# A change to a kernel

A Trainium2 kernel in raw Bass. Each change is traced through the code before it is run; then its result is given, and at the end why.

## The inputs

The reference program's inputs, by name, type and shape:

~~~text
x: float32 [8, 512, 256]
ctx_512: float32 [8, 1601, 128]
g_xattn: float32 [1]
g_ffn: float32 [1]
L0_xattn_Wk: float32 [256, 256]
L0_xattn_bk: float32 [256]
L0_xattn_Wq: float32 [256, 256]
L0_xattn_bq: float32 [256]
L0_xattn_Wv: float32 [256, 256]
L0_xattn_bv: float32 [256]
L0_xattn_Wck: float32 [128, 256]
L0_xattn_bck: float32 [256]
L0_xattn_Wcq: float32 [256, 256]
L0_xattn_bcq: float32 [256]
L0_xattn_Wcv: float32 [128, 256]
L0_xattn_bcv: float32 [256]
L0_xattn_Wp: float32 [256, 256]
L0_xattn_bp: float32 [256]
L0_ffn_router_W: float32 [2, 256, 6]
L0_ffn_router_b: float32 [2, 6]
L0_ffn_gate_bias: float32 [2, 6]
L0_ffn_exp_Wup: float32 [6, 256, 256]
L0_ffn_exp_bup: float32 [6, 256]
L0_ffn_exp_Wg: float32 [6, 256, 256]
L0_ffn_exp_bg: float32 [6, 256]
L0_ffn_exp_Wdown: float32 [6, 256, 256]
L0_ffn_exp_bdown: float32 [6, 256]
L0_ffn_share_Wup: float32 [256, 512]
L0_ffn_share_bup: float32 [512]
L0_ffn_share_Wg: float32 [256, 256]
L0_ffn_share_bg: float32 [256]
L0_ffn_share_Wdown: float32 [256, 256]
L0_ffn_share_bdown: float32 [256]
L0_ffn_norm_w: float32 [2, 256]
~~~

## The kernel

This version passes the check below. Parts that the changes do not touch are left out, as marked.

~~~python
from contextlib import ExitStack
import numpy as np
import concourse.bass as bass
import concourse.mybir as mybir
from concourse.alu_op_type import AluOpType as ALU
ACT = mybir.ActivationFunctionType
AX = mybir.AxisListType
F32, F32R, BF16 = mybir.dt.float32, mybir.dt.float32r, mybir.dt.bfloat16
P = 128
B, T, C = 8, 512, 256
H, D = 16, 16
TC, CC = 1601, 128
KC = C // P
QT = T // P
# ... lines 15 to 25 left out
NE, NS, NL, IW = 6, 2, 2, 256
# ... lines 27 to 36 left out
class Res:
    def __init__(self, nc, ctx, prefix):
        self.nc, self.ctx, self.prefix, self.spare, self.sems = nc, ctx, prefix, {}, []
    def sb(self, name, shape, dt=F32):
        return self.ctx.enter_context(self.nc.sbuf_tensor(self.prefix + name, shape, dt))
    def ps(self, name, shape, dt=F32):
        return self.ctx.enter_context(self.nc.psum_tensor(self.prefix + name, shape, dt))
    def sem(self, name):
        s = self.ctx.enter_context(self.nc.semaphore(self.prefix + name))
        self.sems.append(s)
        return s
    def prime(self, credit=()):
        extra = dict(credit)
        with self.nc.Block() as block:
# ... lines 51 to 55 left out
            for k, engine in enumerate((block.gpsimd, block.vector, block.scalar, block.sync)):
                engine(share(k))
    def carrier(self, eng):
        if id(eng) not in self.spare:
            self.spare[id(eng)] = self.sem(f"spare{len(self.spare)}")
# ... lines 61 to 65 left out
WRITES = ("q0", "q1", "k0", "k1", "c0", "c1", "v")
def written(tag, batches):
    return (64 if tag == "v" else 32) * batches + 1
class Constants:
    STEPS = 3 + 1 + 8
    def __init__(self, r_, a):
        self.a = a
        self.idf = r_.sb("idf", [P, P])
        self.idm, self.mqm = r_.sb("idm", [P, 2, P], BF16), r_.sb("mqm", [P, 2, P], BF16)
        self.tg, self.graw = r_.sb("tg", [P, 2]), r_.sb("graw", [P, 2])
        self.s_g, self.s_m = r_.sem("g"), r_.sem("m")
    def load(self, sp):
        for n, g in enumerate(("g_xattn", "g_ffn")):
            sp.dma_start(self.graw[:, n:n + 1], self.a[g].rearrange("(o c) -> o c", o=1).to_broadcast([P, 1])
                         ).then_inc(self.s_g, 16)
    def identity(self, pool):
        pool.memset(self.idf[:, :], 1.0).then_inc(self.s_m, 1)
        pool.wait_ge(self.s_m, 1)
        pool.affine_select(out=self.idf[:, :], in_=self.idf[:, :], compare_op=ALU.is_equal, fill=0.0, base=0,
# ... lines 85 to 102 left out
class First:
    def __init__(self, r_):
# ... lines 105 to 108 left out
        self.s_ld, self.s_vld, self.s_fill = r_.sem("ld0"), r_.sem("vld0"), r_.sem("fill0")
        self.s_wr = {n: r_.sem("wr_" + n) for n in WRITES}
# ... lines 111 to 131 left out
def stage_project(nc, a, QS, KS, VS, const, first):
    with ExitStack() as ctx:
        r_ = Res(nc, ctx, "pj_")
# ... lines 135 to 149 left out
        NBANK = 6
        acc = [r_.ps(f"acc{i}", [P, T]) for i in range(NBANK)]
        tps = [r_.ps(f"tps{c}", [P, T]) for c in range(KC)]
        s_w = [r_.sem(f"w{n}") for n in range(3)]
        s_bias, s_wH, s_wL = (r_.sem(n) for n in ("bias", "wH", "wL"))
        s_x, s_c = r_.sem("x"), r_.sem("c")
        s_cst, s_ln, s_var, s_rstd, s_xn = (r_.sem(n) for n in ("cst", "ln", "var", "rstd", "xn"))
        s_T, s_xH, s_xL = r_.sem("T"), r_.sem("xH"), r_.sem("xL")
        s_ctxH, s_ctxL = r_.sem("ctxH"), r_.sem("ctxL")
        s_out, s_h, s_fin = (r_.sem(n) for n in ("out", "h", "fin"))
        idf, s_wr = const.idf, first.s_wr
        r_.sems += s_wr.values()
        CH = [402, 400, 400, 400]
        outs = [("q", 0, 0, "q0"), ("q", 1, 0, "q0"), ("q", 0, 1, "q1"), ("q", 1, 1, "q1"),
                ("k", 2, 0, "k0"), ("k", 2, 1, "k1"), ("vs", 0), ("vs", 2)]
        NSELF = len(outs)
        for cg in range(KC):
            at = 0
            for n in CH:
                outs.append(("c", at, cg, f"c{cg}", n))
                at += n
# ... lines 171 to 173 left out
        split = [k for k, o in enumerate(outs) if o[0] in "qkc"]
        rank = {k: j for j, k in enumerate(split)}
# ... lines 176 to 186 left out
        with nc.Block() as block:
            @block.sync
            def _(sp):
                sp.dma_start(xin[:, :, :], a["x"][0].rearrange("(t p) c -> p t c", p=P)).then_inc(s_x, 16)
                for n, w in enumerate(("Wq", "Wcq", "Wk", "Wv")):
# ... lines 192 to 194 left out
                for n, w in enumerate(("Wck", "Wcv")):
                    sp.dma_start(craw[:, n], a[w]).then_inc(s_w[2], 16)
                for n, w in enumerate(("bv", "bcv")):
                    sp.dma_start(bvrow[:, n], a[w].rearrange("(o c) -> o c", o=1).to_broadcast([P, C])).then_inc(s_bias, 16)
                const.load(sp)
                def write(b, tag):
                    ks = writes(tag)
                    tile, cg, c0, _, _ = parts(outs[ks[0]])
                    n = sum(parts(outs[k])[3] for k in ks)
# ... lines 204 to 211 left out
                def body(b, more, more2):
# ... lines 213 to 216 left out
                    for tag in ("q0", "q1", "k0", "k1", "c0", "c1"):
# ... lines 218 to 245 left out
            def _(dve):
# ... lines 247 to 276 left out
                def body(b, more):
                    for k, o in enumerate(outs):
# ... lines 279 to 323 left out
            def _(act):
# ... lines 325 to 342 left out
                def body(b, more, early=None):
                    seen = set()
                    for k, o in enumerate(outs):
# ... lines 346 to 374 left out
            def _(pe):
                def transpose_x(n):
# ... lines 377 to 380 left out
                    for c in range(KC):
                        for t in range(QT):
                            ins = pe.transpose(tps[c][:, t * P:(t + 1) * P], xn[:, t, c * P:(c + 1) * P], idf[:, :])
                        ins.then_inc(s_T, 1)
                def body(b, more):
                    for k, o in enumerate(outs):
# ... lines 387 to 409 left out
                        elif o[0] == "c":
                            cols = slice(o[2] * P, (o[2] + 1) * P)
                            at, n = o[1], o[4]
                            ins = mm3(pe, bank[:, 0:n], cH[:, 0, cols], cL[:, 0, cols], ctxH[:, at:at + n],
                                      ctxL[:, at:at + n], True, True)
# ... lines 415 to 428 left out
def stage_attend(nc, a, QS, KS, VS, YS, XS, XR, idf, idm, mqm, first):
    with ExitStack() as ctx:
        r_ = Res(nc, ctx, "at_")
# ... lines 432 to 443 left out
        ST = [r_.ps(f"ST{i}", [P, T]) for i in range(NB)]
        R = [r_.ps(f"R{i}", [P, 2, T]) for i in range(2)]
        OP = r_.ps("OP", [P, T])
        s_ld = [r_.sem(f"ld{u}") for u in range(NU)]
        s_vld = [r_.sem(f"vld{u}") for u in range(2)]
        s_yst = [r_.sem(f"yst{u}") for u in range(2)]
        s_shd = [r_.sem(f"shd{k}") for k in range(2)]
        s_xs, s_xr, s_one = r_.sem("xs"), r_.sem("xr"), r_.sem("one")
        (s_v, s_st, s_ex, s_msk, s_av, s_fill, s_drain, s_oe, s_ya, s_pm, s_sr, s_rc) = (
            r_.sem(n) for n in ("v", "st", "ex", "msk", "av", "fill", "drain", "oe", "ya", "pm", "sr", "rc"))
# ... lines 454 to 458 left out
        XOFF = [0, 400, 800, TC - XC]
# ... lines 460 to 506 left out
        events = [("MAX", 0, m) for m in range(NMX)] + [("SHIFT", 0, CROSS)]
# ... lines 508 to 515 left out
        slot = {e: k for k, e in enumerate(x for x in events if x[0] in ("MAX", "SHIFT", "OUT"))}
        with nc.Block() as block:
            @block.sync
            def _(sp):
# ... lines 520 to 555 left out
                def clear(n):
                    for dst in XS:
# ... lines 558 to 578 left out
                sp.wait_ge(s_xs, sum(16 * (dst.shape[0] // P) for dst in XS))
# ... lines 580 to 681 left out
            def _(pe):
                def max_tile(n, m, buf):
# ... lines 684 to 698 left out
                    at = T + XOFF[c]
                    for h in range(2):
                        r0 = 64 * h
                        ins = pe.matmul(buf[:, h, 0:XC], Q[u][r0:r0 + 64, CROSS, p, q * P:(q + 1) * P],
                                        K[u][r0:r0 + 64, p, at:at + XC], start=True, stop=True)
# ... lines 704 to 714 left out
                def values(n, s, cols):
                    rows, at, masked = st_rows(s), slice(*cols), cols == halves(s)[-1]
# ... lines 717 to 725 left out
                    for h in range(G):
                        ins = pe.matmul(OP[32 * h:32 * h + 2 * D, at], V[n % 2][0:rows, key_tile(s), h, :],
                                        Pt[(NKT * n + s) % NP][0:rows, h, at],
# ... lines 729 to 731 left out
                for e in events:
# ... lines 733 to 750 left out
                    elif e[0] == "SHIFT":
# ... lines 752 to 755 left out
                        ins = pe.transpose(buf[0:G * QT, 0, 0:P], mx[:, e[2]].rearrange("p h r q -> p (h r q)"), idf[:, :])
                    else:
                        pe.wait_ge(s_oe, 2 * n + (1 if e[2] == CROSS else 2))
                        for q in range(QT):
                            ins = pe.transpose(buf[:, 0, q * P:(q + 1) * P], O[e[2]][:, q * P:(q + 1) * P], idf[:, :])
                    ins.then_inc(s_fill, 1)
class Router:
    def __init__(self, r_):
        self.NRO, self.NRP = 20, 15
        self.HB, self.HT = B // 2, B * QT // 2
        self.NBK = 2 * self.HT + NE - 1
        HT, NBK = self.HT, self.NBK
# ... lines 768 to 781 left out
        self.blk, self.bcmp, self.bexp = r_.sb("blk", [P, NBK]), r_.sb("bcmp", [1, NBK, NE - 1]), r_.sb("bexp", [1, NBK])
        self.IDX = [r_.sb(f"IDX{h}", [P, 2, HT], mybir.dt.uint32) for h in range(2)]
        self.BT = [r_.sb(f"BT{h}", [1, NBK], mybir.dt.int32) for h in range(2)]
        self.WTS = [r_.sb(f"WTS{h}", [P, 2, HT]) for h in range(2)]
        self.RB = r_.ps("RB", [P, T])
        self.LG = self.RB[:, 0:HT * 2 * NE].rearrange("p (t e) -> p t e", t=HT)
        self.s_G, self.s_gate, self.s_th, self.s_rk = (r_.sem(n) for n in ("G", "gate", "th", "rk"))
        self.s_sc = [[r_.sem(f"sc{h}{q}") for q in range(self.HB)] for h in range(2)]
    def gate(self, r, done):
        return (self.NRO + self.NRP) * r + done
    def place(self, r):
        return [("RP", r, i) for i in range(self.NRP)]
    def logits(self, pe, r, q, xH, xL):
        for t in range(QT):
            tok = slice(t * P, (t + 1) * P)
            for k in range(KC):
                for i, x in enumerate((xL, xH)):
# ... lines 799 to 801 left out
    def ranks(self, pe, bank):
        HT = self.HT
# ... lines 804 to 809 left out
    def scatter(self, pool, r, t, j, XS, XR):
# ... lines 811 to 813 left out
        pool.indirect_dma_start(XS[h], bass.IndirectOffsetOnAxis(ap=self.IDX[h][:, j, t:t + 1], axis=0),
# ... lines 815 to 856 left out
    def positions(self, dve, r, i, bank):
        h, HT, NBK, s_gate = r % 2, self.HT, self.NBK, self.s_gate
# ... lines 859 to 883 left out
        elif i == 10:
            ins = dve.tensor_tensor(self.bcmp[:, :, :], self.blk[0:1, :].rearrange("p (b o) -> p b o", o=1
                                                                                  ).to_broadcast([1, NBK, NE - 1]),
                                    row(first[0:1, 1:NE], NBK), ALU.is_ge)
# ... lines 888 to 896 left out
def stage_mix(nc, a, YS, X1S, XS, XR, w, BR, SEL, R, tg, idf):
    with ExitStack() as ctx:
        r_ = Res(nc, ctx, "mx_")
# ... lines 900 to 913 left out
        tp = r_.ps("tp", [P, KC, T])
        op = r_.ps("op", [P, QT, C])
        comb, bias, xt = r_.ps("comb", [P, KC, IW]), r_.ps("bias", [P, KC]), r_.ps("xt", [P, T])
        s_w, s_wH, s_wL, s_b, s_r, s_rw, s_bp, s_e, s_pool = (
            r_.sem(n) for n in ("w", "wH", "wL", "b", "r", "rw", "bp", "e", "pool"))
        s_y, s_f, s_so = ([r_.sem(f"{n}{u}") for u in range(2)] for n in ("y", "f", "so"))
        s_xb, s_T, s_yH, s_yL, s_op, s_x1, s_st, s_ag, s_var, s_rs, s_nm, s_xf = (
            r_.sem(n) for n in ("xb", "T", "yH", "yL", "op", "x1", "st", "ag", "var", "rs", "nm", "xf"))
        s_c, s_bi, s_fH, s_fL, s_cH, s_cL, s_bo = (r_.sem(n) for n in ("c", "bi", "fH", "fL", "cH", "cL", "bo"))
        s_raw, s_rows, s_bc, s_br = (r_.sem(n) for n in ("raw", "rows", "bc", "br"))
        s_t, s_xH, s_xL = (r_.sem(n) for n in ("t", "xH", "xL"))
        NSC = R.HT // 2
        events = []
        for s in range(B + 2):
# ... lines 928 to 938 left out
            elif s == R.HB + 3:
                steps = R.place(0)
# ... lines 941 to 950 left out
        with nc.Block() as block:
# ... lines 952 to 990 left out
            def _(pool):
# ... lines 992 to 996 left out
                def add_bias(b):
                    rows = XR[:, QT * b:QT * (b + 1), :]
                    pool.tensor_tensor(rows, rows, bcast(bp[:, :].rearrange("p (o c) -> p o c", o=1), QT, 1), ALU.add
                                       ).then_inc(s_xb, 1)
# ... lines 1001 to 1005 left out
                pool.iota(R.blk[:, :], pattern=[[P, R.NBK]], base=0, channel_multiplier=0,
# ... lines 1007 to 1025 left out
                for e in events:
                    if e[0] == "O":
# ... lines 1028 to 1031 left out
                        pool.tensor_tensor(rstd[b % 2][:, :], var[b % 2][:, :], expo[:, :], ALU.pow).then_inc(s_rs, 1)
                    elif e[0] == "SC":
                        for j in range(2):
                            R.scatter(pool, e[1], e[2], j, XS, XR)
            @block.vector
            def _(dve):
                dve.wait_ge(s_wH, 1)
                dve.tensor_tensor(wL[:, :, :], wraw[:, :, :], wH[:, :, :].bitcast(F32), ALU.subtract).then_inc(s_wL, 1)
                for e in events:
# ... lines 1041 to 1054 left out
                    elif e[0] == "O":
                        b = e[1]
                        dve.wait_ge(s_xb, b + 1)
# ... lines 1058 to 1092 left out
                    elif e[0] == "X":
                        b = e[1]
                        dve.wait_ge(s_rs, b + 1)
# ... lines 1096 to 1170 left out
            def _(pe):
                for e in events:
                    if e[0] == "A":
# ... lines 1174 to 1177 left out
                        for c in range(KC):
                            for t in range(QT):
                                ins = pe.transpose(tp[:, c, t * P:(t + 1) * P], y[b % 2][:, t, c * P:(c + 1) * P], idf[:, :])
# ... lines 1181 to 1193 left out
                        if x == 0:
                            pe.wait_ge(s_b, 32)
                        else:
                            pe.wait_ge(s_bo, x)
                        for m in range(KC):
                            for k in range(KC):
                                ins = pe.matmul(bias[:, m:m + 1], wg[x % 2][:, k, m * P:(m + 1) * P], w["bu"][:, x, k:k + 1],
                                                start=k == 0, stop=k == KC - 1)
                        ins.then_inc(s_bi, 1)
                    elif e[0] == "O":
                        b = e[1]
                        if b == 0:
                            pe.wait_ge(s_wL, 1)
                        pe.wait_ge(s_yL, KC * (b + 1))
                        if b:
                            pe.wait_ge(s_x1, 2 * b)
                        for t in range(QT):
                            tok = slice(t * P, (t + 1) * P)
                            for c in range(KC):
                                ins = mm3(pe, op[:, t, :], yH[b % 2][:, c, tok], yL[b % 2][:, c, tok], wH[:, c, :], wL[:, c, :],
                                          c == 0, c == KC - 1)
                            if t % 2:
                                ins.then_inc(s_op, 1)
                    elif e[0] == "T":
                        b, c = e[1], e[2]
                        n = KC * b + c
                        pe.wait_ge(s_xf, QT * (b + 1))
                        if n:
                            pe.wait_ge(s_xL, n)
                        if b > R.HB:
                            pe.wait_ge(R.s_gate, R.gate(0, R.NRO + 1))
                        for t in range(QT):
                            ins = pe.transpose(xt[:, t * P:(t + 1) * P], XR[:, QT * b + t, c * P:(c + 1) * P], idf[:, :])
                        ins.then_inc(s_t, 1)
                    elif e[0] == "G":
                        b = e[1]
                        if b == 0:
                            pe.wait_ge(s_rw, 2)
                        pe.wait_ge(s_xL, KC * (b + 1))
                        if b >= R.HB:
                            pe.wait_ge(R.s_gate, R.gate(0, 2))
                        R.logits(pe, b // R.HB, b % R.HB, xH, xL)
                    elif e[0] == "BC":
                        pe.wait_ge(s_bc, 3 * KC)
                        pe.wait_ge(s_cL, NX)
                        for m in range(KC):
                            ins = pe.transpose(comb[0:NB3, 0, m * P:(m + 1) * P], bcx[:, m, :], idf[:, :])
                        ins.then_inc(s_bc, 1)
                    elif e[0] == "RT":
                        pe.wait_ge(R.s_gate, R.gate(0, 15))
                        pe.wait_ge(s_xL, KC * (R.HB + 1))
                        R.ranks(pe, xt)
def stage_experts(nc, a, XR, X1S, XS, RS, w, BR, SEL, R, tg, out, idf):
    with ExitStack() as ctx:
        r_ = Res(nc, ctx, "ex_")
        TT, NHF, HB = B * QT, 2, B // 2
        HT = TT // NHF
        NBK = 2 * HT + NE - 1
        NR = NL * NHF
        NK_ = NR * NBK
        WH, WL, dH, dL, bu, bc = (w[n] for n in ("WH", "WL", "dH", "dL", "bu", "bc"))
        xH, xL = ([r_.sb(f"{n}{u}", [P, KC, T], F32R) for u in range(2)] for n in ("xH", "xL"))
        sg = [r_.sb(f"sg{u}", [P, T]) for u in range(2)]
        af = [r_.sb(f"af{c}", [P, T]) for c in range(KC)]
# ... lines 1258 to 1264 stand in the diff
        rb = [r_.sb(f"rb{u}", [P, C]) for u in range(NX3)]
        NGB = 4
        gb = [[r_.sb(f"gb{u}{j}", [P, C]) for j in range(2)] for u in range(NGB)]
        x1 = [r_.sb(f"x1{u}", [P, C]) for u in range(NGB)]
        sq = r_.sb("sq", [P, C])
        ss, ms, rr = ([r_.sb(f"{n}{u}", [P, QT]) for u in range(2)] for n in ("ss", "ms", "rr"))
        nw = r_.sb("nw", [P, NL, C])
        expo = r_.sb("expo", [P, QT])
        NBANK = 7
        bank = [r_.ps(f"bank{i}", [P, T]) for i in range(NBANK)]
        passes, events, extra = [], [], {}
        NRO, NRP = R.NRO, R.NRP
        def a_pass(r, q, gated, dense):
            passes.append((r, q, gated, dense))
            return len(passes) - 1
        def dense_events(pid, prev, nxt):
            ev = [("U", pid, 0, 0)] + ([("T", nxt, 0)] if nxt is not None else [])
            ev += [("S", prev, t) for t in (0, 1)] if prev is not None else []
            ev += [("U", pid, 1, 0)] + ([("S", prev, t) for t in (2, 3)] if prev is not None else [])
            ev += [("AC", pid, 0), ("U", pid, 0, 1)] + ([("T", nxt, 1)] if nxt is not None else [])
            return ev + [("U", pid, 1, 1), ("AC", pid, 1)]
        def shared_events(r):
            ps = [a_pass(r, q, False, True) for q in range(HB)]
# ... lines 1288 to 1294 stand in the diff
        def at(k, slot, *ev):
            extra.setdefault((k, slot), []).extend(ev)
        def mixed(long, short, every=1):
            out, rest = [], list(short)
            for i, e in enumerate(long):
                out.append(e)
                if i % every == every - 1 and rest:
                    out.append(rest.pop(0))
            return out + rest
        def choose_at(r, k):
            for i in range(NRO):
                at(k + i // 4, 1 + i % 4, ("RO", r, i))
            at(k + 4, 2, ("RT", r))
        def sums_at(r, k0):
            l = r // NHF
            for t in range(HT):
                at(k0 + t, 0, ("GA", r, t))
                at(k0 + t + 3, 1, ("E1", r, t))
                at(k0 + t + 3, 2, ("E2", r, t))
                at(k0 + t + 4, 1, ("ES", r, t))
                g, i = divmod(t, QT)
                if i == QT - 1:
                    at(k0 + t + 5, 1, ("EM", r, g), ("EP", r, g))
                at(k0 + QT * g + 9 + i // 2, 3 + i % 2, ("EN", r, t))
                if l:
# ... lines 1320 to 1326 stand in the diff
                at(2 * t + j, 3, ("SC", 1, t, j))
        for r in range(NHF):
            k0 = NBK * (r + 1) + 3
            sums_at(r, k0)
            for q in range(HB):
                ev = router_events(NHF + r, q)
                at(k0 + QT * q + 11, 2, ev[0])
                at(k0 + QT * q + 11, 4, ev[1])
                at(k0 + QT * q + 12, 3, ev[2])
            choose_at(NHF + r, k0 + QT * HB + 9)
            k1 = NBK * (NHF + r) - 2
            ev = R.place(NHF + r)
# ... lines 1339 to 1356 stand in the diff
            events += [("XTR", k + 2)] if k + 2 < NK_ else []
            events += extra.pop((k, 2), [])
            events += [("ATR", k - 1)] if 0 <= k - 1 < NK_ else []
            events += extra.pop((k, 3), [])
# ... lines 1361 to 1374 stand in the diff
                after(i, ("E1", r, t))
                after(i + 1, ("E2", r, t), *([("GA", r, t + NGB)] if t + NGB < HT else []))
                after(i + 2, ("ES", r, t))
                if t % QT == QT - 1:
                    g = t // QT
                    after(i + 3, ("EM", r, g), ("EP", r, g))
                    for j in range(2):
                        ts = (QT * g + 2 * j, QT * g + 2 * j + 1)
                        after(i + 5 + j, *(("EN", r, x) for x in ts))
                        after(i + 6 + j, *(("EO", r, x) for x in ts))
            events += then.pop(i, [])
        while then:
            i += 1
            events += then.pop(i, [])
        def number(*kinds):
            return {e: i for i, e in enumerate(x for x in events if x[0] in kinds)}
        use, dno, tno = number("U", "UP"), number("S", "DNE"), number("T")
        sno, gno, acno = number("S"), number("G"), number("AC")
        eno, emno, eono = number("E1"), number("EM"), number("EO")
        assert list(eno) == [("E1",) + e[1:] for e in number("E2")] == [("E1",) + e[1:] for e in number("GA")]
        pace, taken = {}, 0
        for e in events:
            if e in use:
                taken = use[e] + 1
            elif e[0] == "SC" and taken:
                pace[e] = taken
        upc, ups = {}, 0
        for e in use:
            upc[e] = (ups + 1, ups + (2 if e[0] == "U" else 1))
            ups = upc[e][1]
        elist = list(eono)
        porder = [e[1] for e in tno if e[2] == 0]
        pslot = {pid: i % 2 for i, pid in enumerate(porder)}
        pbefore = {pid: porder[i - 2] if i >= 2 else None for i, pid in enumerate(porder)}
        cpass = [e[1] for e in acno if e[2] == 0]
        cbefore = {pid: cpass[i - 1] if i else None for i, pid in enumerate(cpass)}
        half_of = lambda pid: passes[pid][0] % NHF
        tiles_of = lambda pid: half_of(pid) * HT + QT * passes[pid][1]
        norm_done = {e: i + 1 for e, i in number("EN").items()}
        shared_done = {}
        for e, i in sno.items():
            shared_done[passes[e[1]][0], QT * passes[e[1]][1] + e[2]] = i + 1
        banks, waits, owner, turn = {}, {}, [None] * NBANK, 0
        for e in events:
            if e[0] in ("T", "U", "S", "UP", "XTR", "ATR", "DNE", "RT"):
                mine = [(turn + i) % NBANK for i in range(2 if e[0] == "U" else 1)]
                turn += len(mine)
                banks[e] = [bank[i] for i in mine]
                waits[e] = [owner[i] for i in mine if owner[i] is not None]
                for i in mine:
                    owner[i] = e
        s_nw, s_e = r_.sem("nw"), r_.sem("e")
        s_T, s_xH, s_xL = (r_.sem(n) for n in ("T", "xH", "xL"))
        s_G, s_gate, s_sc = R.s_G, R.s_gate, R.s_sc
        s_up, s_sg, s_a, s_sum, s_aH, s_aL, s_dn, s_z = (r_.sem(n) for n in ("up", "sg", "a", "sum", "aH", "aL", "dn", "z"))
        s_xt, s_bxH, s_bxL, s_at, s_abH, s_abL, s_rb = (r_.sem(n) for n in ("xt", "bxH", "bxL", "at", "abH", "abL", "rb"))
        s_xb, s_rs = ([r_.sem(f"{n}{u}") for u in range(NX3)] for n in ("xb", "rs"))
        s_ga, s_x1 = ([r_.sem(f"{n}{u}") for u in range(NGB)] for n in ("ga", "x1"))
        s_e1, s_e2, s_ss, s_ms, s_rr, s_en, s_eo, s_out = (r_.sem(n) for n in ("e1", "e2", "ss", "ms", "rr", "en", "eo", "out"))
        def half_and_tile(e):
            return e[1] % NHF, (e[1] % NHF) * HT + e[2]
        with nc.Block() as block:
            @block.sync
            def _(sp):
                for j in range(NL):
                    sp.dma_start(nw[:, j], a["norm_w"][j:j + 1, :].to_broadcast([P, C])).then_inc(s_nw, 16)
                def load_x1(n):
                    b, t = divmod(half_and_tile(elist[n])[1], QT)
                    sp.dma_start(x1[n % NGB][:, :], X1S[b, :, t, :]).then_inc(s_x1[n % NGB], 16)
                for n in range(NGB):
# ... lines 1445 to 1459 stand in the diff
                        sp.wait_ge(s_rb, k + 1)
                        sp.dma_start(RS[r % NHF][b * P:(b + 1) * P, :], rb[k % NX3][:, :]).then_inc(s_rs[k % NX3], 16)
                    elif e[0] == "EO":
                        n = eono[e]
                        h, tile = half_and_tile(e)
                        b, t = divmod(tile, QT)
                        sp.wait_ge(s_eo, n + 1)
                        sp.dma_start(out[b, t * P:(t + 1) * P, :], XR[:, tile, :]).then_inc(s_out, 16)
                        if n + NGB < len(eono):
                            load_x1(n + NGB)
                sp.wait_ge(s_out, 16 * len(eono))
            @block.gpsimd
            def _(pool):
                pool.memset(expo[:, :], -0.5).then_inc(s_e, 1)
                pool.wait_ge(s_e, 1)
                for e in events:
                    if e[0] == "SC":
                        if e in pace:
                            pool.wait_ge(s_a, pace[e])
                        R.scatter(pool, *e[1:], XS, XR)
                    elif e[0] == "GA":
                        r, t, n = e[1], e[2], eno["E1", e[1], e[2]]
                        h = r % NHF
                        if t == 0:
                            for u in range(NX3):
                                pool.wait_ge(s_rs[u], 16 * len([k for k in range(NBK * (r + 1)) if k % NX3 == u]))
                        if n >= NGB:
                            pool.wait_ge(s_e2, n - NGB + 1)
                        for j in range(2):
                            pool.indirect_dma_start(gb[n % NGB][j][:, :], None, RS[h],
                                                    bass.IndirectOffsetOnAxis(ap=R.IDX[h][:, j, t:t + 1], axis=0)
                                                    ).then_inc(s_ga[n % NGB], 16)
                    elif e[0] == "EP":
                        n = emno["EM", e[1], e[2]]
                        pool.wait_ge(s_ms, n + 1)
                        pool.tensor_tensor(rr[n % 2][:, :], ms[n % 2][:, :], expo[:, :], ALU.pow).then_inc(s_rr, 1)
            @block.vector
            def _(dve):
                for e in events:
                    if e[0] == "T":
                        pid, c = e[1], e[2]
                        dve.wait_ge(s_xH, tno[e] + 1)
                        dve.tensor_tensor(xL[pslot[pid]][:, c, :], banks[e][0][:, :], xH[pslot[pid]][:, c, :].bitcast(F32),
                                          ALU.subtract).then_inc(s_xL, 1)
                    elif e[0] == "RO":
                        R.choose(dve, e[1], e[2])
                    elif e[0] == "RP":
                        R.positions(dve, e[1], e[2], banks["RT", e[1]][0])
                    elif e[0] == "U":
                        _, pid, x, c = e
                        dve.wait_ge(s_up, upc[e][1])
                        dve.wait_ge(s_sg, use[e] + 1)
                        if x == 0 and cbefore[pid] is not None:
                            dve.wait_ge(s_aL, acno["AC", cbefore[pid], c] + 1)
                        if x == 1 and acno["AC", pid, c]:
                            dve.wait_ge(s_sum, acno["AC", pid, c])
                        dve.scalar_tensor_tensor((af[c] if x == 0 else tmp)[:, :], banks[e][1][:, :],
                                                 bu[:, NE + x, c:c + 1], sg[use[e] % 2][:, :], ALU.add, ALU.mult
                                                 ).then_inc(s_a, 1)
                    elif e[0] == "AC":
                        _, pid, c = e
                        dve.wait_ge(s_a, use["U", pid, 1, c] + 1)
                        dve.tensor_tensor(af[c][:, :], af[c][:, :], tmp[:, :], ALU.add).then_inc(s_sum, 1)
                        dve.wait_ge(s_aH, acno[e] + 1)
                        dve.tensor_tensor(aL[:, c, :], af[c][:, :], aH[:, c, :].bitcast(F32), ALU.subtract).then_inc(s_aL, 1)
                    elif e[0] == "S":
# ... lines 1526 to 1529 left out
                        dve.wait_ge(s_sc[r % NHF][passes[pid][1]], 16 * 2 * QT * (r // NHF + 1))
                        if r >= NHF:
                            dve.wait_ge(s_en, norm_done["EN", r - NHF, tile % HT])
                        dve.tensor_tensor(XR[:, tile, :], banks[e][0][:, 0:C], XR[:, tile, :], ALU.add).then_inc(s_z, 1)
                    elif e[0] == "XTR":
                        k = e[1]
                        dve.wait_ge(s_bxH, k + 1)
                        dve.tensor_tensor(xbL[k % 2][:, :, :].rearrange("p k n -> p (k n)"), banks[e][0][:, 0:C],
                                          xbH[k % 2][:, :, :].rearrange("p k n -> p (k n)").bitcast(F32), ALU.subtract
                                          ).then_inc(s_bxL, 1)
                    elif e[0] == "UP":
# ... lines 1541 to 1544 left out
                        dve.tensor_tensor(ab[k % 2][:, :], banks[e][0][:, C:2 * C], sg[use[e] % 2][:, 0:C], ALU.mult
                                          ).then_inc(s_a, 1)
                    elif e[0] == "ATR":
                        k = e[1]
                        dve.wait_ge(s_abH, k + 1)
                        dve.tensor_tensor(bL[k % 2][:, :, :].rearrange("p k n -> p (k n)"), banks[e][0][:, 0:C],
# ... lines 1551 to 1573 left out
                    elif e[0] == "EN":
# ... lines 1575 to 1579 left out
                        dve.scalar_tensor_tensor(XR[:, tile, :], XR[:, tile, :], rr[n % 2][:, e[2] % QT:e[2] % QT + 1],
                                                 nw[:, e[1] // NHF, :], ALU.mult, ALU.mult).then_inc(s_en, 1)
# ... lines 1582 to 1589 left out
            def _(act):
                for e in events:
                    if e[0] == "T":
# ... lines 1593 to 1599 left out
                        act.activation(xH[pslot[pid]][:, c, :], banks[e][0][:, :], ACT.Copy).then_inc(s_xH, 1)
                    elif e[0] == "RP" and e[2] == 10:
                        R.tanh(act, e[1])
                    elif e[0] == "U":
# ... lines 1604 to 1607 left out
                        act.activation(sg[use[e] % 2][:, :], banks[e][0][:, :], ACT.Silu, bias=bc[:, NE + x, c:c + 1],
                                       scale=1.0).then_inc(s_sg, 1)
                    elif e[0] == "AC":
                        _, pid, c = e
                        act.wait_ge(s_sum, acno[e] + 1)
                        if cbefore[pid] is not None:
                            act.wait_ge(s_dn, dno["S", cbefore[pid], QT - 1] + 1)
                        act.activation(aH[:, c, :], af[c][:, :], ACT.Copy).then_inc(s_aH, 1)
                    elif e[0] == "XTR":
                        k = e[1]
                        act.wait_ge(s_xt, k + 1)
                        if k >= 2:
                            act.wait_ge(s_up, upc["UP", k - 2][0])
                        act.activation(xbH[k % 2][:, :, :].rearrange("p k n -> p (k n)"), banks[e][0][:, 0:C], ACT.Copy
                                       ).then_inc(s_bxH, 1)
                    elif e[0] == "UP":
# ... lines 1624 to 1626 left out
                        act.activation(sg[use[e] % 2][:, 0:C], banks[e][0][:, 0:C], ACT.Silu).then_inc(s_sg, 1)
                    elif e[0] == "ATR":
# ... lines 1629 to 1632 left out
                        act.activation(bH[k % 2][:, :, :].rearrange("p k n -> p (k n)"), banks[e][0][:, 0:C], ACT.Copy
                                       ).then_inc(s_abH, 1)
                    elif e[0] == "DNE":
                        k = e[1]
                        act.wait_ge(s_dn, dno[e] + 1)
                        if k >= NX3:
                            act.wait_ge(s_rs[k % NX3], 16 * (k // NX3))
                        act.activation(rb[k % NX3][:, :], banks[e][0][:, 0:C], ACT.Copy).then_inc(s_rb, 1)
# ... lines 1641 to 1649 left out
                        act.activation(sq[:, :], XR[:, tile, :], ACT.Square, accum_out=ss[g % 2][:, n % QT:n % QT + 1]
                                       ).then_inc(s_ss, 1)
            @block.tensor
            def _(pe):
                expert = {}
                def bank_free(e):
                    for old in waits[e]:
                        if old[0] == "T":
                            pe.wait_ge(s_xL, tno[old] + 1)
                        elif old[0] in ("U", "UP"):
                            pe.wait_ge(s_a, use[old] + 1)
                        elif old[0] == "S":
                            pe.wait_ge(s_z, sno[old] + 1)
                        elif old[0] == "XTR":
                            pe.wait_ge(s_bxL, old[1] + 1)
                        elif old[0] == "RT":
                            pe.wait_ge(s_gate, R.gate(old[1], NRO + 1))
                        elif old[0] == "ATR":
                            pe.wait_ge(s_abL, old[1] + 1)
                        else:
                            pe.wait_ge(s_rb, old[1] + 1)
                for e in events:
                    if e[0] == "T":
                        _, pid, c = e
                        tile = tiles_of(pid)
                        if passes[pid][0] >= NHF:
                            pe.wait_ge(s_en, norm_done["EN", passes[pid][0] - NHF, tile % HT + QT - 1])
                        bank_free(e)
                        for t in range(QT):
                            ins = pe.transpose(banks[e][0][:, t * P:(t + 1) * P], XR[:, tile + t, c * P:(c + 1) * P], idf[:, :])
                        ins.then_inc(s_T, 1)
                    elif e[0] == "G":
                        pid = e[1]
                        r, q = passes[pid][0:2]
                        u = pslot[pid]
                        pe.wait_ge(s_xL, tno["T", pid, 1] + 1)
                        if r:
                            pe.wait_ge(s_gate, R.gate(r - 1, 2))
                        R.logits(pe, r, q, xH[u], xL[u])
                    elif e[0] == "RT":
                        r = e[1]
                        pe.wait_ge(s_gate, R.gate(r, 15))
                        bank_free(e)
                        R.ranks(pe, banks[e][0])
                    elif e[0] == "U":
                        _, pid, x, c = e
                        u = pslot[pid]
                        pe.wait_ge(s_xL, tno["T", pid, 1] + 1)
                        bank_free(e)
                        cols = slice(c * P, (c + 1) * P)
                        for i in range(2):
                            for k in range(KC):
                                ins = mm3(pe, banks[e][i][:, :], WH[:, NE + x, k, i, cols], WL[:, NE + x, k, i, cols],
                                          xH[u][:, k, :], xL[u][:, k, :], k == 0, k == KC - 1)
                            ins.then_inc(s_up, 1)
                    elif e[0] == "S":
                        _, pid, t = e
                        tok = slice(t * P, (t + 1) * P)
                        pe.wait_ge(s_aL, acno["AC", pid, 1] + 1)
                        bank_free(e)
                        dst = banks[e][0][:, 0:C]
                        pe.matmul(dst, SEL[:, NE, :], BR[:, 2 * C:3 * C], start=True, stop=False)
                        for c in range(KC):
                            ins = mm3(pe, dst, aH[:, c, tok], aL[:, c, tok], dH[:, NE, c, :], dL[:, NE, c, :],
                                      False, c == KC - 1)
# ... lines 1715 to 1724 stand in the diff
                        r, b = divmod(k, NBK)
                        if b == 0:
                            pe.wait_ge(s_gate, R.gate(r, NRO + 13))
                        expert[k] = nc.values_load(R.BT[r % NHF][0:1, b:b + 1], engines=[mybir.EngineType.PE], min_val=0,
                                                   max_val=NE - 1)
                        pe.wait_ge(s_bxL, k + 1)
                        bank_free(e)
                        dst = banks[e][0][:, :]
                        pe.matmul(dst, SEL[:, bass.ds(expert[k], 1), :].rearrange("p o n -> p (o n)"), BR[:, 0:2 * C],
                                  start=True, stop=False)
                        for c in range(KC):
                            row = lambda t: t[:, bass.ds(expert[k], 1), c].rearrange("p o j n -> p (o j n)")
                            ins = mm3(pe, dst, xbH[k % 2][:, c, :], xbL[k % 2][:, c, :], row(WH), row(WL), False, c == KC - 1)
                        ins.then_inc(s_up, 1)
                    elif e[0] == "ATR":
                        k = e[1]
                        pe.wait_ge(s_a, use["UP", k] + 1)
                        bank_free(e)
                        for c in range(KC):
                            ins = pe.transpose(banks[e][0][:, c * P:(c + 1) * P], ab[k % 2][:, c * P:(c + 1) * P], idf[:, :])
                        ins.then_inc(s_at, 1)
                    elif e[0] == "DNE":
                        k = e[1]
                        pe.wait_ge(s_abL, k + 1)
                        bank_free(e)
                        dst = banks[e][0][:, 0:C]
                        pe.matmul(dst, SEL[:, bass.ds(expert[k], 1), :].rearrange("p o n -> p (o n)"), BR[:, 2 * C:3 * C],
                                  start=True, stop=False)
                        for c in range(KC):
                            row = lambda t: t[:, bass.ds(expert[k], 1), c].rearrange("p o n -> p (o n)")
                            ins = mm3(pe, dst, bH[k % 2][:, c, :], bL[k % 2][:, c, :], row(dH), row(dL), False, c == KC - 1)
                        ins.then_inc(s_dn, 1)
def build(nc, a, out):
    QS = nc.dram_tensor("q_parts", [2, NI * GC, 2 * T], F32).ap()
    KS = nc.dram_tensor("k_parts", [2, NI * GC, NK], F32).ap()
    VS = nc.dram_tensor("v_items", [NI, P, NKT, GC], F32).ap()
    YS = nc.dram_tensor("y_rows", [B, P, QT, C], F32).ap()
    X1S = nc.dram_tensor("x1_blocks", [B, P, QT, C], F32).ap()
    HT = B * QT // 2
    XS = [nc.dram_tensor(f"sorted{h}", [(2 * HT + NE - 1) * P, C], F32).ap() for h in range(2)]
    RS = [nc.dram_tensor(f"expert_rows{h}", [(2 * HT + NE - 1) * P, C], F32).ap() for h in range(2)]
    ZS = nc.dram_tensor("shared_rows", [2, HT, P, C], F32).ap()
    with ExitStack() as ctx:
        r_ = Res(nc, ctx, "c_")
        const = Constants(r_, a)
        idf, idm, mqm, tg = const.idf, const.idm, const.mqm, const.tg
        XR = r_.sb("XR", [P, B * QT, C])
        with ExitStack() as held:
            first = First(Res(nc, held, "f_"))
            stage_project(nc, a, QS, KS, VS, const, first)
            stage_attend(nc, a, QS, KS, VS, YS, XS, XR, idf, idm, mqm, first)
        w = {n: r_.sb(n, [P, NX, KC, 2, IW], F32R) for n in ("WH", "WL")}
        w.update({n: r_.sb(n, [P, NE + 1, KC, C], F32R) for n in ("dH", "dL")})
        w.update(bu=r_.sb("bu", [P, NX, KC]), bc=r_.sb("bc", [P, NX, KC]))
        BR, SEL = r_.sb("BR", [96, 3 * C], BF16), r_.sb("SEL", [96, NE + 1, P], BF16)
        R = Router(r_)
        stage_mix(nc, a, YS, X1S, XS, XR, w, BR, SEL, R, tg, idf)
        stage_experts(nc, a, XR, X1S, XS, RS, w, BR, SEL, R, tg, out, idf)
def lay_out(i):
    f = lambda n: np.ascontiguousarray(np.asarray(i[n], np.float32))
    att, ffn = (lambda n: f("L0_xattn_" + n)), (lambda n: f("L0_ffn_" + n))
    up = np.concatenate([ffn("exp_Wup"), ffn("share_Wup").reshape(C, NS, IW).transpose(1, 0, 2)])
    shared = lambda e, s: np.concatenate([ffn(e)] + [ffn(s)[None]] * NS)
    cols = lambda v: v.reshape(*v.shape[:-1], KC, P)
# ... lines 1789 to 1791 left out
    d.update(x=f("x"), ctxT=f("ctx_512").transpose(0, 2, 1), g_xattn=f("g_xattn"), g_ffn=f("g_ffn"),
             Wup=up, WupT=up.transpose(0, 2, 1), Wg=shared("exp_Wg", "share_Wg"), Wd=shared("exp_Wdown", "share_Wdown"),
             bup=cols(bup).transpose(2, 0, 1), bg=cols(shared("exp_bg", "share_bg")).transpose(2, 0, 1),
# ... lines 1795 to 1808 left out
~~~

## The check

Each version is built for the chip and then run in the instruction-level simulator with its race detector on. The run must end, and the outputs must be finite and agree with the reference within bounds. A version can fail by a data race, a semaphore race, a deadlock, NaN or inf, wrong values, a read of memory that it has not written, or a refusal by the build. The simulator fills memory that was never written with NaN and refuses most reads of bytes that still belong to an earlier tile.

## Change 1, to the kernel above

~~~diff
--- before.py
+++ after.py
@@ -1258,7 +1258,7 @@
         tmp = r_.sb("tmp", [P, T])
         aH, aL = (r_.sb(n, [P, KC, T], F32R) for n in ("aH", "aL"))
         NX3 = 3
-        xb = r_.sb("xb", [P, NX3, C])
+        xb = r_.sb("xb", [P, NX3, 2, C])
         xbH, xbL = ([r_.sb(f"{n}{u}", [P, KC, P], F32R) for u in range(2)] for n in ("xbH", "xbL"))
         ab = [r_.sb(f"ab{u}", [P, C]) for u in range(2)]
         bH, bL = ([r_.sb(f"{n}{u}", [P, KC, P], F32R) for u in range(2)] for n in ("bH", "bL"))
@@ -1288,7 +1288,7 @@
             ev = [("T", ps[0], 0), ("T", ps[0], 1)]
             for i, pid in enumerate(ps):
                 ev += dense_events(pid, ps[i - 1] if i else None, ps[i + 1] if i + 1 < HB else None)
-            return ev + [("S", ps[-1], t) for t in range(QT)]
+            return ev, [("S", ps[-1], t) for t in range(QT)]
         def router_events(r, q):
             pid = a_pass(r, q, True, False)
             return [("T", pid, 0), ("T", pid, 1), ("G", pid)]
@@ -1320,7 +1320,9 @@
                     at(k0 + QT * g + 10 + i // 2, 3 + i % 2, ("EO", r, t))
         ev = [("RO", 1, i) for i in range(NRO)]
         ev.insert(16, ("RT", 1))
-        shared = mixed(shared_events(0), ev + R.place(1), 1)
+        dense, sums = shared_events(0)
+        shared = mixed(dense, ev + R.place(1), 1)
+        at(-1, 3, *sums)
         events += mixed(shared, [("SC", 0, t, j) for t in range(HT // 2, HT) for j in range(2)], 3)
         for t in range(HT):
             for j in range(2):
@@ -1339,18 +1341,23 @@
             n = 4 * (k1 - (k0 + QT * HB + 14))
             for i in range(n):
                 at(k1 - n // 4 + i // 4, 1 + i % 4, ev[i])
-            shared = mixed(shared_events(1 + r), ev[n:], 1)
+            dense, sums = shared_events(1 + r)
+            shared = mixed(dense, ev[n:], 1)
+            at(k1, 2, *sums)
             first = shared.index(("RP", NHF + r, 9)) + 1
             rows = [("SC", NHF + r, t, j) for t in range(HT) for j in range(2)]
             at(k1, 0, *shared[:first], *mixed(shared[first:], rows, len(shared[first:]) // len(rows)))
         sums_at(NR - 2, NBK * (NR - 1) + 3)
-        late = {}
-        for r in range(NHF, NR):
-            for b in range(2):
-                late[NBK * r + b] = NBK * r - 2
-        events += [("LD", k) for k in range(3)]
+        loads = [(NBK * r + b, min(2, NBK - b)) for r in range(NR) for b in range(0, NBK, 2)]
+        load_of = {k + i: g for g, (k, n) in enumerate(loads) for i in range(n)}
+        load_at = {}
+        for g, (k, n) in enumerate(loads):
+            if g >= NX3:
+                r = k // NBK
+                load_at[g] = max(sum(loads[g - NX3]) - 3, NBK * r - 2 if r >= NHF else 0)
+        events += [("LD", g) for g in range(NX3)]
         for k in range(-2, NK_ + 2):
-            events += [("LD", j) for j in late if late[j] == k]
+            events += [("LD", g) for g in load_at if load_at[g] == k and k == NBK * (loads[g][0] // NBK) - 2]
             events += extra.pop((k, 0), [])
             events += [("UP", k)] if 0 <= k < NK_ else []
             events += extra.pop((k, 1), [])
@@ -1361,14 +1368,15 @@
             events += [("DNE", k - 2)] if 0 <= k - 2 else []
             events += extra.pop((k, 4), [])
             events += [("ST", k - 2)] if 0 <= k - 2 else []
-            events += [("LD", k + 4)] if 3 <= k + 4 < NK_ and k + 4 not in late else []
+            events += [("LD", g) for g in load_at if load_at[g] == k and k != NBK * (loads[g][0] // NBK) - 2]
         assert not extra
         r, then = NR - 1, {}
         def after(i, *ev):
             then.setdefault(i, []).extend(ev)
         events += [("GA", r, t) for t in range(NGB)]
         i = -1
-        for i, e in enumerate(shared_events(r)):
+        dense, sums = shared_events(r)
+        for i, e in enumerate(dense + sums):
             events.append(e)
             if e[0] == "S":
                 t = QT * passes[e[1]][1] + e[2]
@@ -1445,15 +1453,17 @@
                     load_x1(n)
                 for e in events:
                     if e[0] == "LD":
-                        k = e[1]
+                        g = e[1]
+                        k, n = loads[g]
                         r, b = divmod(k, NBK)
                         h = r % NHF
                         if b == 0:
                             for q in range(HB):
                                 sp.wait_ge(s_sc[h][q], 16 * 2 * QT * (r // NHF + 1))
-                        if k >= NX3:
-                            sp.wait_ge(s_xt, k - NX3 + 1)
-                        sp.dma_start(xb[:, k % NX3, :], XS[h][b * P:(b + 1) * P, :]).then_inc(s_xb[k % NX3], 16)
+                        if g >= NX3:
+                            sp.wait_ge(s_xt, sum(loads[g - NX3]))
+                        sp.dma_start(xb[:, g % NX3, 0:n, :], XS[h][b * P:(b + n) * P, :].rearrange("(n p) c -> p n c", p=P)
+                                     ).then_inc(s_xb[g % NX3], 16)
                     elif e[0] == "ST":
                         k = e[1]
                         r, b = divmod(k, NBK)
@@ -1715,10 +1725,11 @@
                         ins.then_inc(s_dn, 1)
                     elif e[0] == "XTR":
                         k = e[1]
-                        pe.wait_ge(s_xb[k % NX3], 16 * (k // NX3 + 1))
+                        g = load_of[k]
+                        pe.wait_ge(s_xb[g % NX3], 16 * (g // NX3 + 1))
                         bank_free(e)
                         for c in range(KC):
-                            ins = pe.transpose(banks[e][0][:, c * P:(c + 1) * P], xb[:, k % NX3, c * P:(c + 1) * P], idf[:, :])
+                            ins = pe.transpose(banks[e][0][:, c * P:(c + 1) * P], xb[:, g % NX3, k - loads[g][0], c * P:(c + 1) * P], idf[:, :])
                         ins.then_inc(s_xt, 1)
                     elif e[0] == "UP":
                         k = e[1]
~~~

### Trace

1. Hunks in order.
 - `xb` grows from [P, 3, 256] to [P, 3, 2, 256]. It holds three slots of two blocks, 3072 more bytes per partition.
 - `shared_events` returns two lists: the dense part and the last pass's four "S" events.
 - For pass group 0 the sums go to slot (-1, 3).
 - For groups 1 and 2 they go to (k1, 2). `late` and the per-block loads become `loads`, `load_of` and `load_at`.
 - The LD emission conditions change. The tail walks `dense + sums`.
 - SP's LD waits on `s_xt` by load, reads n blocks of `XS[h]`, and increments `s_xb[g % 3]`.
 - PE's XTR waits on `s_xb` by load and reads `xb[:, g % 3, k - loads[g][0], ...]`.

2. Constants. HT = 16, HB = 4, NE = 6, so NBK = 37, NR = 4 and NK_ = 148. `loads` has 19 entries per r: b = 0, 2, ..., 34 with n = 2, then b = 36 with n = 1. That gives 76 loads. Group r = 1 starts at g = 19 (k = 37), r = 2 at g = 38 (k = 74), r = 3 at g = 57 (k = 111). No load crosses a group, and the last row read is 37 * 128, exactly the height of `XS[h]`.

3. Is every load emitted once and before its use?
 - g = 0..2 come before the loop. g = 3: sum(loads[0]) = 2, so max(-1, 0) = 0. It is emitted at the end of iteration 0, while XTR(6) is in iteration 4. g = 4 goes to 1 and g = 5 to 3.
 - g = 19: loads[16] = (32, 2), 34 - 3 = 31. g = 20 gives 33, g = 21 gives 34 and g = 22 gives 36. None equals 35, the special value for r = 1.
 - g = 38, 39, 40: 68, 70 and 71 are raised to 72 and emitted at the start of iteration 72. g = 41: 76 - 3 = 73. XTR(74) is also in iteration 72, later in the list.
 - g = 57, 58, 59: raised from 105, 107, 108 to 109. g = 60 gives 110.
 - The two conditions are complementary, and each value lies inside the loop range, so each load appears once. The order is ascending.

4. Does the slot reuse wait suffice? LD g waits `s_xt` ≥ `sum(loads[g - NX3])`, one past the last block of the slot's former load. For g = 3 that is 2: XTR(0) and XTR(1) done. For g = 21, former load (36, 1), it is 37. XTR for that last block sits in iteration sum - 3, before the end-of-iteration LD. XTR had itself waited for the old load's full count, so no two DMAs share one `s_xb` slot in flight. The Trainium skill's rule of one semaphore per in-flight DMA slot is kept. XTR(k) waits 16 * (g // 3 + 1), for both blocks of the load. Closed.

5. Can SP stall in a cycle at LD 19, now in iteration 31? It waits for all `s_sc[1][q]` at 128. The last scatter, ("SC", 1, 15, 1), is at (31, 3), ahead of the end of iteration 31. Its pace is at most UP(31), whose load is g = 15, long issued. ST(29) precedes the LD on SP. UP(31) needs no later store. No cycle.

6. At LD 38 the scatters of r = 2 come in (72, 0), after the LD in the list. SP therefore waits for pool, and ST(70) waits behind it. Does any scatter need SP? The pace asks for U events of the dense list, which need T, earlier `s_en`, banks, and the readers of those banks. Banks owned by earlier DNE events, up to DNE(69), need `rb` stores ST(66) and earlier, all issued. XTR(73), needed by LD 40 (`s_xt` ≥ 74), is in iteration 71. DNE(70) stands after (72, 0). No cycle. For r = 3 at 109 the EO events of `sums_at(2, 114)` are still ahead, and the same tracing holds.

7. Is a later scatter able to overwrite `XS[0]` during a wider load? SC for r = 2 is paced by at least UP(71). PE reached UP(71) after XTR(36), which waited load 18. Rows of r = 0 are fully read. For `XS[1]`, UP(108) follows load 37. Closed. LD 39 and 40 carry no scatter wait of their own, but SP executes LD 38's waits first.

8. Do the delayed sums alter `mixed`? Dense length: 2 + 8 + 12 + 12 + 10 = 44. n = 4 * (72 - 70) = 8, so ev[8:] is 7 events, RP 8..14. `shared` has 51 entries, and RP 9 is at index 3, so `first` = 4. 47 // 32 = 1, not zero, so the modulo is legal, and all 32 rows are placed. For r = 1 the numbers match (109 - 107 = 2). Group 0: 44 + 36 = 80 entries, every third holds a scatter, room for 26 against 16.

9. Do the delayed S events wait on something later, or leave `aH`, `aL` open? S at (-1, 3) stands after XTR(0) and XTR(1), which need the scatters of half 0; scatters are paced by U only, never by S. DVE's S waits `s_sc` 128, met. At (72, 2) the passes are of r = 1 and need `s_sc[1]` at 128, met by LD 19. At (109, 2), r = 2 needs `s_sc[0]` at 256, met by LD 38, and `s_en` of r = 0, emitted by iteration 62. The next AC is in a later dense list and ACT waits `s_dn` for `dno["S", cbefore[pid], QT - 1]`; `dno`, `sno` and `banks` are recomputed from the new list. Bank owners thus follow the move: `bank_free` waits `s_z` for an S. S for half 0 precedes GA at iteration 40, and S for half 1 at 72 precedes GA at 77. S for r = 2 at 109 precedes 114.

10. Is the XR write by S ordered after its readers? T of the same pass read XR before U, AC and S, and the scatter readers are covered by `s_sc`. The tail's `dense + sums` is the former list unchanged.

11. Operands. The DMA destination `xb[:, g % NX3, 0:n, :]` is [P, n, 256] and the source `(n p) c -> p n c` has the same shape with p outermost and rows contiguous. Partition is dim 0 only, as the Trainium skill's SBUF page requires. Block k - loads[g][0] is 0 or 1. For g = 18, n = 1, index 1 is never read. Every row read was loaded. Rows of `XS` untouched by scatter are covered by the `clear(n)` loop and its wait on `s_xs`, as for the per-block loads. The names `dense`, `sums`, `g`, `n` clash with no later captured name: `r` is reset before the tail and the block functions assign their own.

12. Space. Expert buffers: 16384 + 4096 + 4096 + 2048 + 8192 + 6144 + 4096 + 2048 + 4096 + 3072 + 8192 + 4096 + 1024 + 96 + 2048 + 16 = 69744 bytes. Held, taking NX = 8 (the experts index `NE + x` with x = 0, 1): XR 32768, WH/WL 65536, dH/dL 28672, BR/SEL 3328, constants and bu/bc about 1680, together 131984. Sum 201728 against about 208 KiB = 212992. The router's printed buffers take 1844, leaving about 9,300 for its lines 768 to 781, which are left out. Its typical [P, 16, 6] tile is 384 bytes. The total cannot be formed, and no overflow is shown.

13. Weighing. The riskiest new access is the two-block write into a slot of `xb`, closed by `sp.wait_ge(s_xt, sum(loads[g - NX3]))`. The moved sums keep a consistent event order and gain no wait on a later event. The one open matter is the unseen router space. The forecast is that the version passes.

Verdict before the run: it passes the check (chance of passing: 85 in 100).

### Result

The version passed the check. It also gave the right result on a Trainium2 chip.

## Why change 1 passed

A near version failed with a semaphore race:

~~~text
SemaphoreRace: PE (I-35108) waits for semaphore $232 ex_xb0 >= 16, which can be met by SP (I-28010) (incremented it to 16) and also by SP (I-28013) (incremented it to 32): on hardware the wait may pass after either.
~~~

From that version to this one (the hunks that bear on the fault; 3 others are left out):

~~~diff
--- before.py
+++ after.py
@@ -1259,6 +1259,5 @@
         aH, aL = (r_.sb(n, [P, KC, T], F32R) for n in ("aH", "aL"))
         NX3 = 3
-        NXB = 6
-        xb = r_.sb("xb", [P, NXB, C])
+        xb = r_.sb("xb", [P, NX3, 2, C])
         xbH, xbL = ([r_.sb(f"{n}{u}", [P, KC, P], F32R) for u in range(2)] for n in ("xbH", "xbL"))
         ab = [r_.sb(f"ab{u}", [P, C]) for u in range(2)]
@@ -1350,11 +1349,14 @@
             at(k1, 0, *shared[:first], *mixed(shared[first:], rows, len(shared[first:]) // len(rows)))
         sums_at(NR - 2, NBK * (NR - 1) + 3)
-        late, AHEAD = {}, 7
-        for r in range(NHF, NR):
-            for b in range(AHEAD - 2):
-                late[NBK * r + b] = NBK * r - 2
-        events += [("LD", k) for k in range(AHEAD - 1)]
+        loads = [(NBK * r + b, min(2, NBK - b)) for r in range(NR) for b in range(0, NBK, 2)]
+        load_of = {k + i: g for g, (k, n) in enumerate(loads) for i in range(n)}
+        load_at = {}
+        for g, (k, n) in enumerate(loads):
+            if g >= NX3:
+                r = k // NBK
+                load_at[g] = max(sum(loads[g - NX3]) - 3, NBK * r - 2 if r >= NHF else 0)
+        events += [("LD", g) for g in range(NX3)]
         for k in range(-2, NK_ + 2):
-            events += [("LD", j) for j in late if late[j] == k]
+            events += [("LD", g) for g in load_at if load_at[g] == k and k == NBK * (loads[g][0] // NBK) - 2]
             events += extra.pop((k, 0), [])
             events += [("UP", k)] if 0 <= k < NK_ else []
@@ -1458,7 +1461,8 @@
                             for q in range(HB):
                                 sp.wait_ge(s_sc[h][q], 16 * 2 * QT * (r // NHF + 1))
-                        if k >= NXB:
-                            sp.wait_ge(s_xt, k - NXB + 1)
-                        sp.dma_start(xb[:, k % NXB, :], XS[h][b * P:(b + 1) * P, :]).then_inc(s_xb[k % NX3], 16)
+                        if g >= NX3:
+                            sp.wait_ge(s_xt, sum(loads[g - NX3]))
+                        sp.dma_start(xb[:, g % NX3, 0:n, :], XS[h][b * P:(b + n) * P, :].rearrange("(n p) c -> p n c", p=P)
+                                     ).then_inc(s_xb[g % NX3], 16)
                     elif e[0] == "ST":
                         k = e[1]
@@ -1722,8 +1726,9 @@
                     elif e[0] == "XTR":
                         k = e[1]
-                        pe.wait_ge(s_xb[k % NX3], 16 * (k // NX3 + 1))
+                        g = load_of[k]
+                        pe.wait_ge(s_xb[g % NX3], 16 * (g // NX3 + 1))
                         bank_free(e)
                         for c in range(KC):
-                            ins = pe.transpose(banks[e][0][:, c * P:(c + 1) * P], xb[:, k % NXB, c * P:(c + 1) * P], idf[:, :])
+                            ins = pe.transpose(banks[e][0][:, c * P:(c + 1) * P], xb[:, g % NX3, k - loads[g][0], c * P:(c + 1) * P], idf[:, :])
                         ins.then_inc(s_xt, 1)
                     elif e[0] == "UP":
~~~

The easiest place to break is completion counting on `s_xb`. Each load spreads its 16 increments over time, and PE waits only for a total. The new code keeps three slots and three semaphores under one index. Before load g it runs `sp.wait_ge(s_xt, sum(loads[g - NX3]))`. `s_xt` reaches that sum only after PE has transposed every block of load g - 3, and PE first waited for that load's full count. Load 3, for example, waits for `s_xt` 2, so `s_xb[0]` already stands at 16.

The near version had six slots (`NXB = 6`) but still three semaphores. Its guard, `if k >= NXB`, left loads 0 and 3 with no wait between them, both incrementing `s_xb[0]`. The message names PE's wait for `ex_xb0 >= 16`, met by SP increments to 16 and to 32; those are likely loads 0 and 3.

The message shows the checker's rule at work: where a wait counts a DMA's increment, as here, an increment that it did not count must be ordered after the wait or after the increments that the wait counted, and here load 3's was ordered after neither. The Trainium skill's DMA page gives the chip's reason: two DMAs in flight on one semaphore can fill the count before the first has landed, so each in-flight slot needs its own. It reports stale reads on trn2; the near version's chip behaviour is not run. Pairing blocks deepens prefetch to six blocks without a fourth transfer in flight. The kernel before the change was protected by `sp.wait_ge(s_xt, k - NX3 + 1)`.

The trace in hindsight. The forecast was right. Step 4 decided it: it tied the reuse wait to XTR's own wait for the old load's full count, which is exactly the order the near version lacked. Step 9 states falsely that "scatters are paced by U only"; `use` is `number("U", "UP")`, so UP events pace them too, as steps 5 and 7 used. Its conclusion that S never paces them stands. The load schedule, the 44 dense events, the 51 and 80 entries and the 201728 bytes recount correctly. Step 12 rested on left-out router lines, with a guessed tile; step 11 relied on the mostly unprinted `clear(n)`. The result settles space, the moved sums' event order and the absence of a deadlock.

To carry over. When a change deepens DMA prefetch, compare the number of loads that may be in flight with the number of completion semaphores, and check that each load's reuse wait implies that the previous full count on the same semaphore was already reached.
